# Deeper software pipelining between the score units and their probability-times-value products in the fused attention and FFN plan

A Trainium2 kernel in raw Bass, reviewed for correctness before it was run.

## The reference

~~~python
import numpy as np
import jax
import jax.numpy as jnp
def _softmax(x, axis=-1):
    return jax.nn.softmax(x, axis=axis)
def _gelu(x):
    return jax.nn.gelu(x, approximate=True)
def _silu(x):
    return jax.nn.silu(x)
def _sigmoid(x):
    return jax.nn.sigmoid(x)
def _layernorm(x, axis=-1, eps=1e-05):
    m = jnp.mean(x, axis=axis, keepdims=True)
    v = jnp.var(x, axis=axis, keepdims=True)
    return (x - m) / jnp.sqrt(v + eps)
def _scatter_add(tgt, idx, src, axis=0):
    return tgt.at[idx].add(src)
def _segment_sum(src, seg, n):
    return jax.ops.segment_sum(src, seg, n)
kernel_name = 'mk_seq_postln_d1_jaxref_r8_489696'
def setup_inputs(seed: int=0):
    np.random.seed(seed)
    _w = jnp.asarray
    def _L0_attn_setup():
        import jax, jax.numpy as jnp
        import numpy as np
        import math
        D_MODEL = 128
        N_HEADS = 16
        DH = D_MODEL // N_HEADS
        THETA = 10000.0
        def _rope_tables(S):
            inv_freq = 1.0 / THETA ** (jnp.arange(0, DH, 2, dtype=jnp.float32) / DH)
            ang = jnp.arange(S, dtype=jnp.float32)[:, None] * inv_freq[None, :]
            cos = jnp.concatenate([jnp.cos(ang), jnp.cos(ang)], axis=-1)
            sin = jnp.concatenate([jnp.sin(ang), jnp.sin(ang)], axis=-1)
            return (cos, sin)
        def _apply_rope(x, cos, sin):
            x1, x2 = jnp.split(x, 2, axis=-1)
            rot = jnp.concatenate([-x2, x1], axis=-1)
            c = cos[None, :, None, :]
            s = sin[None, :, None, :]
            return x * c + rot * s
        key = jax.random.key(seed)
        k1, k2, k3 = jax.random.split(key, 3)
        x = jax.random.normal(k1, (4, 256, D_MODEL), dtype=jnp.float32)
        qkv = 0.01 * jax.random.normal(k2, (3 * D_MODEL, D_MODEL), dtype=jnp.float32)
        wo = 0.01 * jax.random.normal(k3, (D_MODEL, D_MODEL), dtype=jnp.float32)
        return {'x': x, 'qkv': qkv, 'wo': wo}
    _L0_attn_in = _L0_attn_setup()
    def _L0_ffn_setup():
        import jax, jax.numpy as jnp
        import numpy as np
        DIM = 128
        HIDDEN = 384
        SCALE = 1.0 / 127.0
        def _dequant(w_int, dtype):
            return w_int.astype(dtype) * jnp.asarray(SCALE, dtype)
        key = jax.random.key(seed)
        k_x, k_g, k_u, k_d = jax.random.split(key, 4)
        x = jax.random.normal(k_x, (4, 256, DIM), dtype=jnp.float32)
        w_gate = jax.random.randint(k_g, (HIDDEN, DIM), -127, 128, dtype=jnp.int32)
        w_up = jax.random.randint(k_u, (HIDDEN, DIM), -127, 128, dtype=jnp.int32)
        w_down = jax.random.randint(k_d, (DIM, HIDDEN), -127, 128, dtype=jnp.int32)
        return {'x': x, 'w_gate': w_gate, 'w_up': w_up, 'w_down': w_down}
    _L0_ffn_in = _L0_ffn_setup()
    _d = {'L0_attn_x': _L0_attn_in['x'], 'L0_attn_qkv': _L0_attn_in['qkv'], 'L0_attn_wo': _L0_attn_in['wo'], 'L0_ffn_w_gate': _L0_ffn_in['w_gate'], 'L0_ffn_w_up': _L0_ffn_in['w_up'], 'L0_ffn_w_down': _L0_ffn_in['w_down']}
    _x0 = _d['L0_attn_x']
    _d['L0_attn_x'] = jax.random.normal(jax.random.fold_in(jax.random.key(seed), 1), (2, 1024, 128), dtype=_x0.dtype)
    del _x0
    return _d
def reference(L0_attn_x, L0_attn_qkv, L0_attn_wo, L0_ffn_w_gate, L0_ffn_w_up, L0_ffn_w_down):
    def _L0_attn_ref(x, qkv, wo):
        import jax, jax.numpy as jnp
        import numpy as np
        import math
        D_MODEL = 128
        N_HEADS = 16
        DH = D_MODEL // N_HEADS
        THETA = 10000.0
        def _rope_tables(S):
            inv_freq = 1.0 / THETA ** (jnp.arange(0, DH, 2, dtype=jnp.float32) / DH)
            ang = jnp.arange(S, dtype=jnp.float32)[:, None] * inv_freq[None, :]
            cos = jnp.concatenate([jnp.cos(ang), jnp.cos(ang)], axis=-1)
            sin = jnp.concatenate([jnp.sin(ang), jnp.sin(ang)], axis=-1)
            return (cos, sin)
        def _apply_rope(x, cos, sin):
            x1, x2 = jnp.split(x, 2, axis=-1)
            rot = jnp.concatenate([-x2, x1], axis=-1)
            c = cos[None, :, None, :]
            s = sin[None, :, None, :]
            return x * c + rot * s
        B, S, D = x.shape
        QKV = x @ qkv.T
        Q, K, V = jnp.split(QKV, 3, axis=-1)
        q = Q.reshape(B, S, N_HEADS, DH)
        k = K.reshape(B, S, N_HEADS, DH)
        v = V.reshape(B, S, N_HEADS, DH)
        cos, sin = _rope_tables(S)
        q = _apply_rope(q, cos, sin)
        k = _apply_rope(k, cos, sin)
        q = q.transpose(0, 2, 1, 3)
        k = k.transpose(0, 2, 1, 3)
        v = v.transpose(0, 2, 1, 3)
        scores = jnp.einsum('bhsd,bhtd->bhst', q, k) / math.sqrt(float(DH))
        mask = jnp.tril(jnp.ones((S, S), dtype=scores.dtype))
        scores = scores * mask
        scores = jnp.where(scores == 0.0, -jnp.inf, scores)
        attn = jax.nn.softmax(scores, axis=-1)
        out = jnp.einsum('bhst,bhtd->bhsd', attn, v)
        out = out.transpose(0, 2, 1, 3).reshape(B, S, D)
        return out @ wo.T
    def _L0_ffn_ref(x, w_gate, w_up, w_down):
        import jax, jax.numpy as jnp
        import numpy as np
        DIM = 128
        HIDDEN = 384
        SCALE = 1.0 / 127.0
        def _dequant(w_int, dtype):
            return w_int.astype(dtype) * jnp.asarray(SCALE, dtype)
        wg = _dequant(w_gate, x.dtype)
        wu = _dequant(w_up, x.dtype)
        wd = _dequant(w_down, x.dtype)
        gate = jnp.einsum('bsd,hd->bsh', x, wg)
        up = jnp.einsum('bsd,hd->bsh', x, wu)
        h = jax.nn.silu(gate) * up
        return jnp.einsum('bsh,dh->bsd', h, wd)
    x = L0_attn_x
    x = _layernorm(x + _L0_attn_ref(x, L0_attn_qkv, L0_attn_wo), axis=-1)
    x = _layernorm(x + _L0_ffn_ref(x, L0_ffn_w_gate, L0_ffn_w_up, L0_ffn_w_down), axis=-1)
    return x
_drawn_inputs = setup_inputs
def setup_inputs(seed=0):
    import zlib
    import numpy as np
    out = dict(_drawn_inputs(seed))
    spreads = {}
    factors = {'L0_attn_qkv': 8.0, 'L0_attn_wo': 8.0}
    for name, (base, spread) in spreads.items():
        noise = np.random.default_rng([zlib.crc32(name.encode()), seed]).standard_normal(out[name].shape)
        drawn = base * np.exp(spread * noise) if base else spread * noise
        out[name] = jnp.asarray(drawn.astype(out[name].dtype))
    for name, factor in factors.items():
        out[name] = (out[name] * factor).astype(out[name].dtype)
    return out
~~~

## The kernel before

This version passed the check below.

~~~python
from contextlib import ExitStack
import concourse.bass as bass
from concourse import mybir
F32 = mybir.dt.float32
BF16 = mybir.dt.bfloat16
I32 = mybir.dt.int32
ALU = mybir.AluOpType
ACT = mybir.ActivationFunctionType
AX_X = mybir.AxisListType.X
P = 128
B, S, D = 2, 1024, 128
HEADS, DH = 16, 8
HID = 384
NHC = HID // P
C = 512
CT = C // P
HALVES = S // C
NCH = B * HALVES
NT = S // P
SCORE_SCALE = float(DH) ** -0.5
DEQUANT = 1.0 / 127.0
EPS = 1e-5
RING = 3
NP = 8
LAG = 4
SETS, GROUPS = 2, 2
PAIRS = HEADS // 2
TERMS = ((0, 1, 2), (3, 4, 5), (6, 7)), ((0, 3, 6), (1, 4, 7), (2, 5))
QBUF = (0, 1, 2, 0)
def group_units(half):
    units = []
    first = half * CT
    for i in range(first):
        for jp in range(2):
            units.append(([(jp, jl, i, 0, C, 0) for jl in range(2)], None, [i] if jp else []))
    for jp in range(2):
        units.append(([(jp, jl, first, 0, C, 0) for jl in range(2)], "first", [first] if jp else []))
    for jp in range(2):
        pieces = []
        for jl in range(2):
            pieces += [(jp, jl, first + 1, 0, 3 * P, P), (jp, jl, first + 3, 3 * P, P, 3 * P)]
        units.append((pieces, "outer", [first + 1, first + 3] if jp else []))
    units.append(([(jp, jl, first + 2, 2 * P * jp, 2 * P, 2 * P) for jp in range(2) for jl in range(2)],
                  "inner", [first + 2]))
    return units
def make_plan():
    def attend(b, half):
        units = group_units(half)
        return [("score", b, half, st, g, n, n == len(units) - 1 and g == 1)
                for st in range(SETS) for g in range(GROUPS) for n in range(len(units))]
    def prepare(c):
        return [("xT", c), ("q", c), ("k", c), ("v", c), ("bound", c)]
    def finish(e):
        return [("oT", e), ("onT", e), ("proj", e), ("norm", e, 0), ("x1T", e), ("gateup", e, 0), ("gateup", e, 1),
                ("gateup", e, 2), ("down", e), ("norm", e, 1)]
    def weave(units, extra, at):
        out, n = [], 0
        for i, u in enumerate(units):
            while n < len(extra) and at[n] <= i:
                out.append(extra[n])
                n += 1
            out.append(u)
        return out + extra[n:]
    plan = [("weights",)] + prepare(0)
    plan += weave(attend(0, 0), prepare(1), [1, 3, 5, 7, 9])
    plan += weave(attend(0, 1), prepare(2) + [("ffnw", 0), ("ffnw", 1)] + finish(0) + prepare(3),
                  [1, 3, 5, 7, 9, 10, 12, 14, 16, 18, 19, 24, 26, 28, 30, 35, 36, 40, 41, 42, 44, 46])
    plan += weave(attend(1, 1), finish(1), [6, 9, 12, 13, 20, 24, 27, 30, 35, 36])
    plan += weave(attend(1, 0), finish(3), [5, 7, 9, 10, 14, 15, 16, 17, 19, 20])
    out, due, seen, block = [], [], 0, 0
    total = sum(it[0] == "score" for it in plan)
    for it in plan:
        out.append(it)
        if it[0] != "score":
            continue
        due.append((seen + LAG, ("pv", seen)))
        if it[6]:
            due.append((seen + LAG + 1, ("outputs", block)))
            block += 1
        while due and (due[0][0] <= seen or seen == total - 1):
            out.append(due.pop(0)[1])
        seen += 1
    return out + finish(2)
def build(nc, x, qkv, wo, w_gate, w_up, w_down, cos_t, sin_t, out, stacks):
    plan = make_plan()
    slotted = [it for it in plan if it[0] in ("weights", "xT", "q", "k", "v", "ffnw", "score", "oT", "onT", "proj", "x1T",
                                              "gateup", "down")]
    scores = [it for it in plan if it[0] == "score"]
    units = {half: group_units(half) for half in range(HALVES)}
    blocks = []
    for it in scores:
        if it[1:4] not in blocks:
            blocks.append(it[1:4])
    finishing = [it[1] for it in plan if it[0] == "proj"]
    qk_items = [it for it in plan if it[0] in ("q", "k")]
    by_act = [it for it in slotted if it[0] in ("weights", "xT", "v", "ffnw", "onT", "x1T", "gateup")
              or (it[0] in ("q", "k") and it[1] > 0)]
    by_dve = [it for it in slotted if it[0] in ("oT", "proj", "down")
              or (it[0] in ("q", "k") and it[1] == 0)]
    diagonal = [it for it in scores if units[it[2]][it[5]][1]]
    with ExitStack() as ctx:
        def sb(name, shape, dt=F32):
            return ctx.enter_context(nc.sbuf_tensor(name, shape, dt))
        def sem(name):
            return ctx.enter_context(nc.semaphore(name))
        slots = [ctx.enter_context(nc.psum_tensor(f"slot{i}", [P, 2, C], F32)) for i in range(RING)]
        o_acc = [ctx.enter_context(nc.psum_tensor(f"o_acc{i}", [P, C], F32)) for i in range(2)]
        ident = sb("ident", [P, P])
        x_sb = sb("x_sb", [P, B * NT, P])
        xT = sb("xT", [P, 2, C])
        w_qkv = sb("w_qkv", [P, 3, P])
        w_o = sb("w_o", [P, P])
        w_ffn_i = sb("w_ffn_i", [P, 3, HID], I32)
        w_ffn = w_ffn_i[:].bitcast(F32)
        wT = sb("wT", [P, 5, P])
        woT = sb("woT", [P, P])
        ffT = sb("ffT", [P, 3, HID])
        cos_sb = sb("cos_sb", [P, S])
        sin_sb = sb("sin_sb", [P, S])
        raw = sb("raw", [P, 2, C])
        qk = sb("qk", [P, 2, C])
        parts = sb("parts", [P, 2, 3, C], BF16)
        qs = sb("qs", [P, 3, PAIRS, C], BF16)
        ks = sb("ks", [P, NCH, PAIRS, C], BF16)
        vs = sb("vs", [P, B * NT, SETS * 4, GROUPS, 32])
        p_sb = sb("p_sb", [P, NP, 2, C])
        o_sb = sb("o_sb", [P, SETS, C])
        den_inv = sb("den_inv", [P, SETS * CT * 4, GROUPS])
        o_rows = sb("o_rows", [P, CT, SETS, 64])
        o_n = sb("o_n", [P, C])
        y = sb("y", [P, 2, CT, P])
        x1T = sb("x1T", [P, C])
        st6 = sb("st6", [P, CT, 6])
        mv = sb("mv", [P, CT, 2])
        minus_half = sb("minus_half", [P, CT])
        ve = sb("ve", [P, CT])
        rstd = sb("rstd", [P, CT])
        gu = sb("gu", [P, 2, 2, C])
        eg = sb("eg", [P, 2, C])
        hT = sb("hT", [P, NHC, C])
        peak = sb("peak", [P, NCH, 2])
        x_loaded = [sem(f"x_loaded{c}") for c in range(NCH)]
        w_qkv_loaded = sem("w_qkv_loaded")
        w_o_loaded = sem("w_o_loaded")
        w_ffn_loaded = sem("w_ffn_loaded")
        rope_loaded = sem("rope_loaded")
        ident_ready = sem("ident_ready")
        vs_preset = sem("vs_preset")
        ffn_dequantised = sem("ffn_dequantised")
        weights_permuted = sem("weights_permuted")
        product_ready = sem("product_ready")
        act_emptied = sem("act_emptied")
        dve_emptied = sem("dve_emptied")
        exp_done = sem("exp_done")
        zeros_masked = sem("zeros_masked")
        causal_masked = sem("causal_masked")
        pv_done = sem("pv_done")
        o_copied = sem("o_copied")
        parts_ready = sem("parts_ready")
        bound_taken = sem("bound_taken")
        stack_written = [sem(f"stack_written{c}") for c in range(NCH)]
        stack_read = [[sem(f"stack_read{c}_{st}") for st in range(SETS)] for c in range(NCH)]
        dve_chain = sem("dve_chain")
        pool_chain = sem("pool_chain")
        stats_ready = sem("stats_ready")
        rows_normalised = sem("rows_normalised")
        hidden_ready = sem("hidden_ready")
        out_written = [sem(f"out_written{i}") for i in range(2)]
        block = ctx.enter_context(nc.Block())
        def number(items, it):
            return items.index(it) + 1
        def slot_of(it):
            return slots[slotted.index(it) % RING]
        def wait_product(eng, it):
            eng.wait_ge(product_ready, number(slotted, it))
        def wait_emptied(eng, it):
            if it[0] == "score":
                eng.wait_ge(zeros_masked, number(scores, it))
            elif it in by_act:
                eng.wait_ge(act_emptied, number(by_act, it))
            else:
                eng.wait_ge(dve_emptied, number(by_dve, it))
        chunk_rows = x.rearrange("b (c t p) d -> (b c) p t d", c=HALVES, p=P)
        out_rows = out.rearrange("b (c t p) d -> (b c) p t d", c=HALVES, p=P)
        def head_columns(ap):
            return ap.rearrange("p (a jl g d) -> p jl d a g", jl=2, g=2, d=DH)
        @block.sync
        def _(sp):
            sp.dma_start(w_qkv[:], qkv.rearrange("(t p) d -> p t d", p=P)).then_inc(w_qkv_loaded, 16)
            sp.dma_start(cos_sb[:], cos_t).then_inc(rope_loaded, 16)
            sp.dma_start(sin_sb[:], sin_t).then_inc(rope_loaded, 16)
            sp.dma_start(x_sb[:, CT:2 * CT, :], chunk_rows[1]).then_inc(x_loaded[1], 16)
            sp.dma_start(w_o[:], wo).then_inc(w_o_loaded, 16)
            for c in range(2, NCH):
                sp.dma_start(x_sb[:, c * CT:(c + 1) * CT, :], chunk_rows[c]).then_inc(x_loaded[c], 16)
            for n, w in enumerate((w_gate, w_up)):
                sp.dma_start(w_ffn_i[:, n, :].rearrange("p (t d) -> p t d", t=NHC),
                             w.rearrange("(t p) d -> p t d", p=P)).then_inc(w_ffn_loaded, 16)
            sp.dma_start(w_ffn_i[:, 2, :], w_down).then_inc(w_ffn_loaded, 16)
            for it in plan:
                if it[0] in ("q", "k"):
                    c, n = it[1], "qk".index(it[0])
                    sp.wait_ge(parts_ready, number(qk_items, it))
                    for part, terms in enumerate(TERMS[n]):
                        step = terms[1] - terms[0]
                        sp.dma_start(stacks[c, n, terms[0]:terms[-1] + 1:step].rearrange("t p s -> p t s"),
                                     parts[:, n, part, :].unsqueeze(1).to_broadcast([P, len(terms), C])
                                     ).then_inc(stack_written[c], 16)
                if it[0] == "v":
                    c = it[1]
                    sp.wait_ge(stack_written[c], 6 * 16)
                    if c == 3:
                        sp.wait_ge(product_ready, number(slotted, [i for i in scores if i[1:3] == (0, 0)][-1]))
                    for st in range(SETS):
                        for n, stack in ((0, qs[:, QBUF[c]]), (1, ks[:, c])):
                            for jl in range(2):
                                src = stacks[c, n, :, 64 * jl:64 * jl + 64, :].rearrange(
                                    "t (d a) s -> t d (a s)", d=DH)[:, :, st * 4 * C:(st + 1) * 4 * C]
                                sp.dma_start(stack[64 * jl:64 * jl + 64, 4 * st:4 * st + 4, :]
                                             .rearrange("p a s -> p (a s)"), src).then_inc(stack_read[c][st], 16)
                if it[0] == "norm" and it[2] == 1:
                    e = finishing.index(it[1])
                    sp.wait_ge(rows_normalised, 2 * e + 2)
                    sp.dma_start(out_rows[it[1]], y[:, e % 2]).then_inc(out_written[e % 2], 16)
            for i in range(2):
                sp.wait_ge(out_written[i], 16 * NCH // 2)
        def rotate_and_split(eng, nce, chain, c, n, first, second):
            half = c % HALVES
            cs = slice(half * C, (half + 1) * C)
            def link(ins):
                chain[0] += 1
                ins.then_inc(chain[1], 1)
                eng.wait_ge(chain[1], chain[0])
            if n == 1 and c == 0:
                eng.wait_ge(parts_ready, 1)
            link(nce.tensor_tensor(raw[:, 0], first, cos_sb[:, cs], ALU.mult))
            last = nce.tensor_tensor(raw[:, 1], second, sin_sb[:, cs], ALU.mult)
            if c == 0:
                last.then_inc(dve_emptied, 1)
                eng.wait_ge(dve_emptied, n + 1)
            else:
                link(last)
            if n == 0 and c > 0:
                eng.wait_ge(bound_taken, c)
            link(nce.tensor_tensor(qk[:, n], raw[:, 0], raw[:, 1], ALU.add))
            if c > 0:
                eng.wait_ge(stack_written[c - 1], 6 * 16)
            link(nce.tensor_copy(parts[:, n, 0], qk[:, n]))
            link(nce.tensor_tensor(raw[:, 0], qk[:, n], parts[:, n, 0], ALU.subtract))
            link(nce.tensor_copy(parts[:, n, 1], raw[:, 0]))
            nce.tensor_tensor(parts[:, n, 2], raw[:, 0], parts[:, n, 1], ALU.subtract).then_inc(parts_ready, 1)
        @block.gpsimd
        def _(pool):
            chain = [0, pool_chain]
            def link(ins):
                chain[0] += 1
                ins.then_inc(pool_chain, 1)
                pool.wait_ge(pool_chain, chain[0])
            link(nc.gpsimd.memset(ident[:], 0.0))
            nc.gpsimd.affine_select(out=ident[:], in_=ident[:], compare_op=ALU.not_equal, fill=1.0, base=0,
                                    pattern=[[-1, P]], channel_multiplier=1).then_inc(ident_ready, 1)
            link(nc.gpsimd.memset(vs[:, 0:CT], 0.0))
            for g in range(GROUPS):
                last = nc.gpsimd.memset(vs[:, 0:CT, :, g, 16 + 8 * g:24 + 8 * g], 1.0)
            last.then_inc(vs_preset, 1)
            link(nc.gpsimd.memset(vs[:, CT:B * NT], 0.0))
            for g in range(GROUPS):
                last = nc.gpsimd.memset(vs[:, CT:B * NT, :, g, 16 + 8 * g:24 + 8 * g], 1.0)
            last.then_inc(vs_preset, 1)
            link(nc.gpsimd.memset(minus_half[:], -0.5))
            pool.wait_ge(w_ffn_loaded, 48)
            nc.gpsimd.tensor_scalar(w_ffn, w_ffn_i[:], DEQUANT, None, ALU.mult).then_inc(ffn_dequantised, 1)
            for it in plan:
                kind = it[0]
                if kind in ("q", "k") and it[1] > 0:
                    pool.wait_ge(act_emptied, number(by_act, it))
                    rotate_and_split(pool, nc.gpsimd, chain, it[1], "qk".index(kind), raw[:, 0], raw[:, 1])
                elif kind == "score" and it in diagonal:
                    u = scores.index(it)
                    blk = p_sb[:, u % NP].rearrange("p a c -> p (a c)")
                    diag = units[it[2]][it[5]][1]
                    views = {"first": [blk.rearrange("p (a c) -> p a c", a=2)[:, :, 0:P]],
                             "outer": [blk.rearrange("p (a c) -> p a c", a=2)[:, :, lo:lo + P] for lo in (0, 3 * P)],
                             "inner": [blk.rearrange("p (a c) -> p a c", a=4)[:, :, 0:P]]}[diag]
                    pool.wait_ge(zeros_masked, u + 1)
                    for view in views:
                        last = nc.gpsimd.affine_select(out=view, in_=view, compare_op=ALU.is_ge, fill=0.0, base=0,
                                                       pattern=[[0, view.shape[1]], [1, P]], channel_multiplier=-1)
                    last.then_inc(causal_masked, 1)
                elif kind == "norm":
                    e, which = finishing.index(it[1]), it[2]
                    n = 2 * e + which
                    rows = y[:, e % 2]
                    pool.wait_ge(stats_ready, n + 1)
                    link(nc.gpsimd.tensor_scalar(ve[:], mv[:, :, 1], EPS, None, ALU.add))
                    link(nc.gpsimd.tensor_tensor(rstd[:], ve[:], minus_half[:], ALU.pow))
                    for t in range(CT):
                        last = nc.gpsimd.tensor_scalar(rows[:, t], rows[:, t], mv[:, t, 0:1], rstd[:, t:t + 1],
                                                       ALU.subtract, ALU.mult)
                    last.then_inc(rows_normalised, 1)
                elif kind == "gateup":
                    e, hc = finishing.index(it[1]), it[2]
                    m = (3 * e + hc) % 2
                    pool.wait_ge(act_emptied, number(by_act, it))
                    link(nc.gpsimd.tensor_scalar(eg[:, m], eg[:, m], 1.0, 0.5, ALU.add, ALU.mult))
                    link(nc.gpsimd.tensor_tensor(gu[:, m, 0], gu[:, m, 0], gu[:, m, 1], ALU.mult))
                    if e:
                        pool.wait_ge(product_ready, number(slotted, ("down", finishing[e - 1])))
                    nc.gpsimd.tensor_tensor(hT[:, hc], gu[:, m, 0], eg[:, m], ALU.mult).then_inc(hidden_ready, 1)
        @block.scalar
        def _(act):
            act.dma_start(x_sb[:, 0:CT, :], chunk_rows[0]).then_inc(x_loaded[0], 16)
            for it in plan:
                kind = it[0]
                if it in by_act:
                    slot = slot_of(it)
                    wait_product(act, it)
                if kind == "weights":
                    nc.scalar.activation(wT[:, 4], slot[:, 1, P:2 * P], ACT.Copy)
                    nc.scalar.activation(woT[:], slot[:, 1, 0:P],
                                         ACT.Copy).then_inc(act_emptied, 1)
                elif kind == "xT":
                    if it[1] >= 2:
                        wait_product(act, ("v", it[1] - 2))
                    nc.scalar.activation(xT[:, it[1] % 2], slot[:, 0], ACT.Copy).then_inc(act_emptied, 1)
                elif kind in ("q", "k") and it[1] > 0:
                    act.wait_ge(parts_ready, number(qk_items, it) - 1)
                    nc.scalar.activation(raw[:].rearrange("p a b -> p (a b)"),
                                         slot[:].rearrange("p a b -> p (a b)"), ACT.Copy).then_inc(act_emptied, 1)
                elif kind == "v":
                    c = it[1]
                    act.wait_ge(vs_preset, 1 if c == 0 else 2)
                    src = slot[:, 0].rearrange("p (t j g d) -> p t j g d", t=CT, g=GROUPS, d=DH)
                    for g in range(GROUPS):
                        last = nc.scalar.activation(vs[:, c * CT:(c + 1) * CT, :, g, 8 * g:8 * g + 8],
                                                    src[:, :, :, g, :], ACT.Copy)
                    last.then_inc(act_emptied, 1)
                elif kind == "ffnw":
                    if it[1] == 0:
                        nc.scalar.activation(ffT[:, 0], slot[:, 0, 0:HID], ACT.Copy)
                        nc.scalar.activation(ffT[:, 1], slot[:, 1, 0:HID], ACT.Copy).then_inc(act_emptied, 1)
                    else:
                        nc.scalar.activation(ffT[:, 2], slot[:, 0, 0:HID], ACT.Copy).then_inc(act_emptied, 1)
                elif kind == "score":
                    u = scores.index(it)
                    wait_product(act, it)
                    if u >= NP:
                        act.wait_ge(pv_done, u - NP + 1)
                    nc.scalar.activation(p_sb[:, u % NP].rearrange("p a c -> p (a c)"),
                                         slot_of(it)[:].rearrange("p a c -> p (a c)"), ACT.Exp,
                                         scale=SCORE_SCALE).then_inc(exp_done, 1)
                elif kind == "outputs":
                    k = it[1]
                    last_unit = max(u for u, i in enumerate(scores) if i[1:4] == blocks[k])
                    act.wait_ge(pv_done, last_unit + 1)
                    if k >= 2:
                        wait_product(act, ("oT", finishing[k // 2 - 1]))
                    nc.scalar.activation(o_sb[:, k % 2], o_acc[k % 2][:], ACT.Copy).then_inc(o_copied, 1)
                elif kind == "onT":
                    e = finishing.index(it[1])
                    if e:
                        wait_product(act, ("proj", finishing[e - 1]))
                    nc.scalar.activation(o_n[:], slot[:, 0], ACT.Copy).then_inc(act_emptied, 1)
                elif kind == "x1T":
                    e = finishing.index(it[1])
                    if e:
                        wait_product(act, ("gateup", finishing[e - 1], 2))
                    nc.scalar.activation(x1T[:], slot[:, 0], ACT.Copy).then_inc(act_emptied, 1)
                elif kind == "gateup":
                    n = 3 * finishing.index(it[1]) + it[2]
                    if n >= 2:
                        act.wait_ge(hidden_ready, n - 1)
                    nc.scalar.activation(eg[:, n % 2], slot[:, 0], ACT.Tanh, scale=0.5)
                    nc.scalar.activation(gu[:, n % 2].rearrange("p a c -> p (a c)"), slot[:].rearrange("p a c -> p (a c)"),
                                         ACT.Copy).then_inc(act_emptied, 1)
        @block.vector
        def _(dve):
            chain = [0, dve_chain]
            def link(ins):
                chain[0] += 1
                ins.then_inc(dve_chain, 1)
                dve.wait_ge(dve_chain, chain[0])
            for it in plan:
                kind = it[0]
                if kind == "weights":
                    wait_product(dve, it)
                    for n in range(2):
                        src = head_columns(slot_of(it)[:, 0, n * P:(n + 1) * P])
                        for twin in range(2):
                            dst = wT[:, 2 * n + twin].rearrange("p (jl d a g) -> p jl d a g", jl=2, d=DH, g=2)
                            for jl in range(2):
                                if twin == 0:
                                    last = nc.vector.tensor_copy(dst[:, jl], src[:, jl])
                                else:
                                    for lo in (0, 4):
                                        last = nc.vector.tensor_copy(dst[:, jl, lo:lo + 4],
                                                                     src[:, jl, 4 - lo:8 - lo])
                    last.then_inc(weights_permuted, 1)
                elif kind in ("q", "k") and it[1] == 0:
                    wait_product(dve, it)
                    dve.wait_ge(rope_loaded, 32)
                    slot = slot_of(it)
                    rotate_and_split(dve, nc.vector, chain, 0, "qk".index(kind), slot[:, 0], slot[:, 1])
                elif kind == "bound":
                    c = it[1]
                    dve.wait_ge(parts_ready, 2 * c + 2)
                    nc.vector.tensor_reduce(peak[:, c], qk[:], AX_X, ALU.max,
                                            apply_absolute_value=True).then_inc(bound_taken, 1)
                elif kind == "score":
                    u = scores.index(it)
                    dve.wait_ge(exp_done, u + 1)
                    e = p_sb[:, u % NP].rearrange("p a c -> p (a c)")
                    nc.vector.scalar_tensor_tensor(out=e, in0=slot_of(it)[:].rearrange("p a c -> p (a c)"),
                                                   scalar=0.0, in1=e, op0=ALU.not_equal,
                                                   op1=ALU.mult).then_inc(zeros_masked, 1)
                elif kind == "oT":
                    e = finishing.index(it[1])
                    wait_product(dve, it)
                    strips = slot_of(it)[:].rearrange("p a (t r) -> p (a t) r", r=32)
                    link(nc.vector.reciprocal(den_inv[:], strips[:, :, 16:32:8]))
                    if e:
                        wait_product(dve, ("onT", finishing[e - 1]))
                    for st in range(SETS):
                        for g in range(GROUPS):
                            mine = strips[:, 4 * CT * st:4 * CT * (st + 1), 8 * g:8 * g + 8]
                            inv = den_inv[:, 4 * CT * st:4 * CT * (st + 1), g:g + 1]
                            last = nc.vector.tensor_tensor(
                                o_rows[:, :, st].rearrange("p t (j g d) -> p t j g d", g=GROUPS, d=DH)[:, :, :, g],
                                mine.rearrange("p (t j) d -> p t j d", j=4),
                                inv.rearrange("p (t j) o -> p t j o", j=4).to_broadcast([P, CT, 4, DH]), ALU.mult)
                    last.then_inc(dve_emptied, 1)
                elif kind in ("proj", "down"):
                    e = finishing.index(it[1])
                    wait_product(dve, it)
                    rows = y[:, e % 2].rearrange("p t d -> p (t d)")
                    if kind == "proj":
                        dve.wait_ge(x_loaded[it[1]], 16)
                        if e >= 2:
                            dve.wait_ge(out_written[e % 2], 16 * (e // 2))
                    other = x_sb[:, it[1] * CT:(it[1] + 1) * CT, :].rearrange("p t d -> p (t d)")
                    nc.vector.tensor_tensor(rows, slot_of(it)[:, 0], other if kind == "proj" else rows,
                                            ALU.add).then_inc(dve_emptied, 1)
                elif kind == "norm":
                    e, which = finishing.index(it[1]), it[2]
                    dve.wait_ge(dve_emptied, number(by_dve, (("proj", "down")[which], it[1])))
                    if 2 * e + which:
                        dve.wait_ge(rows_normalised, 2 * e + which)
                    for t in range(CT):
                        last = nc.vector.bn_stats(st6[:, t], y[:, e % 2, t])
                    link(last)
                    for t in range(CT):
                        last = nc.vector.bn_aggr(mv[:, t], st6[:, t])
                    last.then_inc(stats_ready, 1)
        @block.tensor
        def _(pe):
            def mm(o, lhsT, rhs, start=True, stop=True, **kw):
                return nc.tensor.matmul(o, lhsT, rhs, start=start, stop=stop, **kw)
            for it in plan:
                kind = it[0]
                if it in slotted:
                    slot = slot_of(it)
                    n = slotted.index(it) - RING
                    if n >= 0:
                        wait_emptied(pe, slotted[n])
                if kind == "weights":
                    pe.wait_ge(ident_ready, 1)
                    pe.wait_ge(w_qkv_loaded, 16)
                    for n in range(3):
                        where = slot[:, 0, n * P:(n + 1) * P] if n < 2 else slot[:, 1, P:2 * P]
                        nc.tensor.transpose(where, w_qkv[:, n], ident[:])
                    pe.wait_ge(w_o_loaded, 16)
                    last = nc.tensor.transpose(slot[:, 1, 0:P], w_o[:], ident[:])
                elif kind == "xT":
                    c = it[1]
                    pe.wait_ge(x_loaded[c], 16)
                    for t in range(CT):
                        last = nc.tensor.transpose(slot[:, 0, t * P:(t + 1) * P], x_sb[:, c * CT + t], ident[:])
                elif kind in ("q", "k"):
                    c, n = it[1], "qk".index(kind)
                    pe.wait_ge(weights_permuted, 1)
                    pe.wait_ge(act_emptied, number(by_act, ("xT", c)))
                    for twin in range(2):
                        last = mm(slot[:, twin], wT[:, 2 * n + twin], xT[:, c % 2])
                elif kind == "v":
                    c = it[1]
                    for t in range(CT):
                        last = mm(slot[:, 0, t * P:(t + 1) * P], xT[:, c % 2, t * P:(t + 1) * P], wT[:, 4])
                elif kind == "ffnw":
                    pe.wait_ge(ffn_dequantised, 1)
                    for bank, w in enumerate(((0, 1), (2,))[it[1]]):
                        for hc in range(NHC):
                            last = nc.tensor.transpose(slot[:, bank, hc * P:(hc + 1) * P],
                                                       w_ffn[:, w, hc * P:(hc + 1) * P], ident[:])
                elif kind == "score":
                    _, b, half, st, g, n, _ = it
                    q_c = b * HALVES + half
                    pe.wait_ge(stack_read[q_c][st], 4 * 16)
                    for jp, jl, i, col, width, first in units[half][n][0]:
                        pair = 4 * st + 2 * jp + g
                        k_c, k_t = b * HALVES + i // CT, i % CT
                        rows = slice(64 * jl, 64 * jl + 64)
                        last = mm(slot[:, jl, col:col + width], ks[rows, k_c, pair, k_t * P:(k_t + 1) * P],
                                  qs[rows, QBUF[q_c], pair, first:first + width])
                elif kind == "pv":
                    u = it[1]
                    _, b, half, st, g, n, block_ends = scores[u]
                    k = blocks.index((b, half, st))
                    pieces, diag, done = units[half][n]
                    if not done:
                        continue
                    if diag:
                        pe.wait_ge(causal_masked, number(diagonal, scores[u]))
                    else:
                        pe.wait_ge(zeros_masked, u + 1)
                    if g == 0 and done[0] == 0:
                        pe.wait_ge(act_emptied, number(by_act, ("v", b * HALVES + half)))
                        if k >= 2:
                            pe.wait_ge(o_copied, k - 1)
                    held = [(u + m, piece) for m in range(-1 if diag != "inner" else 0, 1)
                            for piece in units[half][n + m][0]]
                    for tile in done:
                        for v, (jp, jl, i, col, width, first) in held:
                            if i != tile:
                                continue
                            j = 2 * jp + jl
                            last = mm(o_acc[k % 2][32 * j:32 * j + 32, first:first + width],
                                      vs[:, b * NT + i, 4 * st + j, g, :],
                                      p_sb[:, v % NP, jl, col:col + width],
                                      start=(g == 0 and i == 0), stop=(block_ends and jp == 1 and jl == 1),
                                      skip_group_check=True)
                    last.then_inc(pv_done, 1 if diag == "inner" else 2)
                elif kind == "oT":
                    e = finishing.index(it[1])
                    pe.wait_ge(o_copied, 2 * e + 2)
                    for st in range(SETS):
                        for t in range(CT):
                            last = nc.tensor.transpose(slot[:, st, t * P:(t + 1) * P],
                                                       o_sb[:, st, t * P:(t + 1) * P], ident[:])
                elif kind == "onT":
                    pe.wait_ge(dve_emptied, number(by_dve, ("oT", it[1])))
                    for t in range(CT):
                        last = nc.tensor.transpose(slot[:, 0, t * P:(t + 1) * P], o_rows[:, t].rearrange("p a r -> p (a r)"), ident[:])
                elif kind == "proj":
                    pe.wait_ge(act_emptied, number(by_act, ("onT", it[1])))
                    for t in range(CT):
                        last = mm(slot[:, 0, t * P:(t + 1) * P], o_n[:, t * P:(t + 1) * P], woT[:])
                elif kind == "x1T":
                    e = finishing.index(it[1])
                    pe.wait_ge(rows_normalised, 2 * e + 1)
                    for t in range(CT):
                        last = nc.tensor.transpose(slot[:, 0, t * P:(t + 1) * P], y[:, e % 2, t], ident[:])
                elif kind == "gateup":
                    pe.wait_ge(act_emptied, number(by_act, ("x1T", it[1])))
                    for w in range(2):
                        last = mm(slot[:, w], ffT[:, w, it[2] * P:(it[2] + 1) * P], x1T[:])
                elif kind == "down":
                    e = finishing.index(it[1])
                    pe.wait_ge(hidden_ready, 3 * e + 3)
                    for t in range(CT):
                        for hc in range(NHC):
                            last = mm(slot[:, 0, t * P:(t + 1) * P], hT[:, hc, t * P:(t + 1) * P],
                                      ffT[:, 2, hc * P:(hc + 1) * P], start=(hc == 0), stop=(hc == NHC - 1))
                if it in slotted:
                    last.then_inc(product_ready, 1)
_INS = ["L0_attn_x", "L0_attn_qkv", "L0_attn_wo", "L0_ffn_w_gate", "L0_ffn_w_up", "L0_ffn_w_down"]
def rope_tables():
    import numpy as np
    inv = (1.0 / np.float32(10000.0) ** (np.arange(0, DH, 2, dtype=np.float32) / np.float32(DH))).astype(np.float32)
    ang = np.arange(S, dtype=np.float32)[:, None] * inv[None, :]
    d = (np.arange(P) // PAIRS) % DH
    cos = np.cos(ang).astype(np.float32).T[d % (DH // 2)]
    sin = np.sin(ang).astype(np.float32).T[d % (DH // 2)]
    sin = np.where((d < DH // 2)[:, None], -sin, sin).astype(np.float32)
    return np.ascontiguousarray(cos), np.ascontiguousarray(sin)
def kernel(**inputs):
    import numpy as _np
    import concourse.bacc as _bacc
    from concourse import mybir as _mybir
    from concourse.bass_utils import run_bass_kernel_spmd as _run
    nc = _bacc.Bacc("TRN2", target_bir_lowering=False, num_devices=1)
    arrays, args = {}, []
    cos, sin = rope_tables()
    for name, a in [(n, inputs[n]) for n in _INS] + [("cos", cos), ("sin", sin)]:
        a = _np.ascontiguousarray(a)
        arrays[f"in_{name}_dram"] = a
        args.append(nc.dram_tensor(f"in_{name}_dram", a.shape, _mybir.dt.from_np(a.dtype), kind="ExternalInput").ap())
    args.append(nc.dram_tensor("out_0_dram", (B, S, D), F32, kind="ExternalOutput").ap())
    args.append(nc.dram_tensor("stacks_dram", (NCH, 2, 8, P, C), BF16, kind="Internal").ap())
    build(nc, *args)
    r = _run(nc, [arrays], core_ids=[0])
    return r.results[0]["out_0_dram"]
~~~

## The change

The plan issues each attention score unit on the tensor engine and the matching probability-times-value product `LAG` units later, so that exponential, zero mask and causal mask can finish in between. Raising `LAG` from 4 to 5 gives ScalarE, VectorE and GpSimd one more unit of time before TensorE needs `p_sb`. The ring of `NP = 8` probability buffers is meant to absorb the extra unit in flight. The evacuation of each block's accumulator, `("outputs", block)`, moves along with the products.

~~~diff
--- before.py
+++ after.py
@@ -21,9 +21,9 @@
 DEQUANT = 1.0 / 127.0
 EPS = 1e-5
 RING = 3
 NP = 8
-LAG = 4
+LAG = 5
 SETS, GROUPS = 2, 2
 PAIRS = HEADS // 2
 TERMS = ((0, 1, 2), (3, 4, 5), (6, 7)), ((0, 3, 6), (1, 4, 7), (2, 5))
 QBUF = (0, 1, 2, 0)
~~~

## The check

The check is the build for the chip, then a run in the instruction-level simulator with its race detector on. The run must end, and the outputs must be finite and agree with the reference within bounds. The ways it can end:

A. it passes
B. a data race: two accesses to the same memory (SBUF, PSUM or DRAM) that nothing orders, a PSUM bank conflict among them
C. a semaphore race: a wait that different increments can meet, or an increment or clear that is not ordered with a wait and can change what the wait sees
D. deadlock or hang: instructions wait on each other for ever, whether the build finds the cycle, the simulator stops, or the run times out
E. NaN or inf turns up in an output or on the way
F. wrong values: finite, but they differ from the reference by more than the check allows
G. a read of memory that was never written or still holds another tile's data, or an access out of bounds
H. the build refuses the kernel: no space, an operand or instruction that the hardware rules do not allow, or a check of the builder such as low-precision accumulation
I. the chip stops the program with an error

## The review, before the run

`LAG` acts only in `make_plan`. It moves `pv` items and `outputs` items relative to the scores, while the `finish` and `prepare` items stay at their fixed `weave` positions. So the questions are whether the buffers still cover the distance, and whether any fixed item now precedes something it waits for.

**p_sb ring.** The exp of unit u waits `pv_done >= u - NP + 1`, so reuse is guarded at any lag. If unit u-8 opens a pair, it is released by pv u-7, which TensorE now issues just after score u-2. TensorE needs nothing from exp u to get there. Safe, no race and no cycle.

**pv_done counts.** Pairs add 2 at their second unit and "inner" adds 1, so the count after a finished unit u is u+1. Unchanged.

**PSUM slots.** `wait_emptied(pe, slotted[n])` runs over `slotted`, which holds no pv or outputs item. Its order is the same as before. Safe.

**o_acc and o_sb.** The pv of block k waits `o_copied >= k - 1`, and `outputs` k waits for the `oT` product of the earlier pair. The tightest pv case is block 7: its first product follows score 140 and needs outputs 5, planned after score 129. These waits all point backwards in the plan.

**q/k stacks, `vs`, rotation, FFN, layouts, numerics.** Untouched by the lag. The order of sums in each accumulator is the same.

**oT against outputs.** This place deserves the least trust. TensorE's `oT` does `pe.wait_ge(o_copied, 2 * e + 2)`. ScalarE raises `o_copied` in `outputs`, so `outputs` 2e+1 must not stand behind anything that needs TensorE to get past `oT`.

A half-0 chunk has 4 × 5 = 20 units and a half-1 chunk has 4 × 13 = 52. The scores are therefore numbered 0–19, 20–71, 72–123 and 124–143.

- e=0: block 1 ends at 19, so outputs 1 comes after score 25. `oT` stands before score 34. Fine.
- e=1: block 3 ends at 71, so outputs 3 is due at 71+6 = 77. `oT` is woven at 6, before score 78. Plan: score 77, outputs 3, pv 72, oT. It just fits.
- e=2 (chunk 3): block 5 ends at 123. Pv 123 is due at 128, and outputs 5 is due at `seen + LAG + 1` = 129. `weave(attend(1, 0), finish(3), [5, 7, ...])` puts `oT` before unit 5, which is score 129.
- e=3: `finish(2)` follows the final flush. Fine.

For e=2 the plan reads: score 128, pv 123, oT 3, score 129, outputs 5, pv 124. TensorE stops in `oT` waiting for `o_copied >= 6`. Only outputs 0–4 have run, so the count is 5.

ScalarE's next item after exp 128 is the exp of score 129, whose `wait_product(act, it)` needs the product directly after `oT` in `slotted`. TensorE issues that product only after `oT`. Outputs 5 sits behind that exp in ScalarE's in-order stream, although its own condition, `pv_done >= 124`, is already met by pv 123.

TensorE waits for ScalarE and ScalarE waits for TensorE. VectorE then waits for the `oT` product, GpSimd for `zeros_masked` 130, and SyncE for `rows_normalised` 6. Nothing else increments `o_copied`.

With `LAG = 4`, outputs 5 was due at 128 and came before `oT`, so the old version ran.

No earlier fault appears. Every wait up to score 128 points to an earlier plan item, and no guard on a buffer was weakened. The change allocates nothing and alters no operand, so the build rules are unaffected.

Chances: A 2%, B 1%, C 1%, D 94%, E 0.5%, F 0.5%, G 0.5%, H 0.3%, I 0.2%.
Forecast: D

## The result

The version deadlocked.

~~~text
DeadlockException: Deadlock detected!
simulate(): machine quiescent with 34 timeline(s) still parked — deadlock:
  core 0 I-1078: parked on SemWait { wait: SyncWait { sync_type: semaphore, id: 112, ant_name: Some("product_ready"), wait_mode: sem_ge_imm, wait_value: Some(166), wait_reg: None }, receive_overhead_ns: 4 }
  core 0 I-136: parked on SemWait { wait: SyncWait { sync_type: semaphore, id: 137, ant_name: Some("rows_normalised"), wait_mode: sem_ge_imm, wait_value: Some(6), wait_reg: None }, receive_overhead_ns: 0 }
  core 0 I-1548: parked on SemWait { wait: SyncWait { sync_type: semaphore, id: 112, ant_name: Some("product_ready"), wait_mode: sem_ge_imm, wait_value: Some(165), wait_reg: None }, receive_overhead_ns: 7 }
  core 0 I-1550: parked on DeviceAcquire { device: Engine { engine: DVE, component: WAIT_STAGE }, role: OTHER, parts: DeviceParts { mask: 65535, mode: 0 } }
  core 0 I-2855: parked on DeviceAcquire { device: Engine { engine: PE, component: WAIT_STAGE }, role: OTHER, parts: DeviceParts { mask: 65535, mode: 0 } }
  core 0 I-2855: parked on SemWait { wait: SyncWait { sync_type: semaphore, id: 119, ant_name: Some("o_copied"), wait_mode: sem_ge_imm, wait_value: Some(6), wait_reg: None }, receive_overhead_ns: 29 }
  core 0 I-2856: parked on DeviceAcquire { device: Engine { engine: PE, component: WAIT_STAGE }, role: OTHER, parts: DeviceParts { mask: 65535, mode: 0 } }
  core 0 I-2857: parked on DeviceAcquire { device: Engine { engine: PE, component: WAIT_STAGE }, role: OTHER, parts: DeviceParts { mask: 65535, mode: 0 } }
  core 0 I-2858: parked on DeviceAcquire { device: Engine { engine: PE, component: WAIT_STAGE }, role: OTHER, parts: DeviceParts { mask: 65535, mode: 0 } }
  core 0 I-2859: parked on DeviceAcquire { device: Engine { engine: PE, component: WAIT_STAGE }, role: OTHER, parts: DeviceParts { mask: 65535, mode: 0 } }
  core 0 I-2860: parked on DeviceAcquire { device: Engine { engine: PE, component: WAIT_STAGE }, role: OTHER, parts: DeviceParts { mask: 65535, mode: 0 } }
  core 0 I-2861: parked on DeviceAcquire { device: Engine { engine: PE, component: WAIT_STAGE }, role: OTHER, parts: DeviceParts { mask: 65535, mode: 0 } }
  core 0 I-2862: parked on DeviceAcquire { device: Engine { engine: PE, component: WAIT_STAGE }, role: OTHER, parts: DeviceParts { mask: 65535, mode: 0 } }
  core 0 I-485: parked on SemWait { wait: SyncWait { sync_type: semaphore, id: 116, ant_name: Some("zeros_masked"), wait_mode: sem_ge_imm, wait_value: Some(130), wait_reg: None }, receive_overhead_ns: 35 }
[cut]
~~~

## The repair

A later version passed the same check. Against the failing version:

~~~diff
--- before.py
+++ after.py
@@ -21,8 +21,8 @@
 DEQUANT = 1.0 / 127.0
 EPS = 1e-5
 RING = 3
-NP = 8
-LAG = 5
+NP = 7
+LAG = 4
 SETS, GROUPS = 2, 2
 PAIRS = HEADS // 2
 TERMS = ((0, 1, 2), (3, 4, 5), (6, 7)), ((0, 3, 6), (1, 4, 7), (2, 5))
~~~

## Why

**The fault.** `LAG = 5` moves one `outputs` item past the `oT` item that waits for it. The two kinds are placed by different rules in `make_plan`. The outputs item is dated by the lag: `due.append((seen + LAG + 1, ("outputs", block)))`. The `oT` item sits at a fixed place in the weave: `weave(attend(1, 0), finish(3), [5, 7, 9, 10, 14, 15, 16, 17, 19, 20])`.

**The arithmetic.** `group_units` gives 5 units for half 0 and 13 for half 1, and each chunk runs them four times. The scores are therefore numbered 0–19, 20–71, 72–123 and 124–143. Block 5 is the second set of chunk 3 and ends at score 123. With `LAG = 5` its outputs item is due at 129 and is emitted after score 129. `("oT", 3)` goes before unit 5 of `attend(1, 0)`, which is score 129. With `LAG = 4` the item was due at 128 and so came before `oT`.

**Code order.** TensorE's stream reads pv 123, `oT` 3, score 129. ScalarE's stream reads exp 128, exp 129, outputs 5. TensorE stops in `oT` at `pe.wait_ge(o_copied, 2 * e + 2)`. Chunk 3 is third in `finishing`, so e = 2 and the wait is for 6. Outputs 0–4 have raised the semaphore to 5. The sixth increment belongs to outputs 5, which follows exp 129 in ScalarE's stream. Exp 129 waits for the product of score 129, which TensorE issues only after `oT`. Neither engine can move.

**The log.** The slotted items up to score 123 number 159: 1 + 4 + 24 + 70 + 60. Scores 124–128 are 160–164, `oT` 3 is 165 and score 129 is 166.
- `o_copied` at 6 is TensorE in `oT`.
- `product_ready` at 166 is ScalarE's exp of score 129.
- `product_ready` at 165 is VectorE in its own `oT` branch.
- `zeros_masked` at 130 is GpSimd's causal mask of score 129.
- `rows_normalised` at 6 is the output store of chunk 3 on the sync engine.

The PE and DVE entries parked on `WAIT_STAGE` are I-2855 itself, which also carries the `o_copied` wait, and instructions queued behind these waits.

**The repair.** `LAG = 4` removes the fault. Outputs 5 is emitted after score 128, ahead of `oT`, so ScalarE reaches it without the product of score 129. This is a cure: the cyclic order is gone from the plan, and no wait was weakened.

`NP = 7` has nothing to do with the deadlock. The version before the change passed with `NP = 8` and `LAG = 4`, so the lag alone is enough. `NP` does not enter `make_plan`. It only shortens the `p_sb` ring and, with it, the guard `act.wait_ge(pv_done, u - NP + 1)`.

**Not settled.** No run shows `LAG = 5` with `oT` of chunk 3 moved from weave position 5 to 6. By the same counting this would put `oT` after outputs 5 (not run). The log is cut, so the remaining parked timelines are not seen.

## On a chip

The same waits would hang the chip, because the cycle lies in the order of the two instruction streams and does not depend on timing. The Trainium skill's "Debugging Trainium Hangs" names an unsatisfiable set of semaphore waits as a cause of kernel hangs, and by the code no other instruction raises `o_copied`. No run on a chip is shown.

## The review in hindsight

The review was right, and its prediction matches the log in detail: waits for `o_copied` at 6, `zeros_masked` at 130 and `rows_normalised` at 6.

The deciding step was to separate what the lag moves from what stays put: "the `finish` and `prepare` items stay at their fixed `weave` positions". The review then tested each `oT` against its `outputs` with real unit numbers. The e = 1 case fits with no unit to spare and the e = 2 case fails by one, so a check of e = 0 or e = 1 alone would have suggested a pass. It also noted that outputs 5 already had its data from pv 123. This shows that the block comes from ScalarE's stream order and not from a late product.

One small addition: it calls block 7 the tightest case for the accumulators. Block 2 has the same distance: its first product follows score 26 and needs outputs 0 after score 15, against 140 and 129. Nothing depends on this.

## What to carry to other kernels

When one constant shifts some items of a schedule and others keep hand-written positions, recompute the order of every pair of a fixed and a shifted item in which one waits for the other. Do it for every chunk, since here one pair still fitted with no unit to spare and the next did not. A deeper buffer ring does not help if the increment stands, in its own engine's stream, behind an instruction that needs a product which the waiting engine issues after its wait.
